# A change to a kernel

A Trainium2 kernel in raw Bass. Each change is traced through the code before it is run; then its result is given, and at the end why.

## The inputs

From the reference program:

~~~python
kernel_name = 'mk_hybrid_d1_jaxref_r8_0067f2'
~~~

The reference program's inputs, by name, type and shape:

~~~text
L0_attn_a_x: float32 [8, 512, 128]
L0_attn_a_w_qkv: float32 [384, 128]
L0_attn_a_w_proj: float32 [128, 128]
L0_attn_a_b_proj: float32 [128]
L0_attn_a_w_dwc: float32 [128, 3]
L0_attn_a_b_dwc: float32 [128]
L0_attn_b_Wr: float32 [128, 128]
L0_attn_b_Wk: float32 [128, 128]
L0_attn_b_Wv: float32 [128, 128]
L0_attn_b_Wo: float32 [128, 128]
L0_attn_b_W1: float32 [512, 128]
L0_attn_b_b1: float32 [512]
L0_attn_b_W2: float32 [128, 512]
L0_attn_b_b2: float32 [128]
L0_attn_b_ln1_g: float32 [128]
L0_attn_b_ln1_b: float32 [128]
L0_attn_b_ln2_g: float32 [128]
L0_attn_b_ln2_b: float32 [128]
L0_ffn_Wg: float32 [128, 8]
L0_ffn_W1: float32 [8, 128, 256]
L0_ffn_W3: float32 [8, 128, 256]
L0_ffn_W2: float32 [8, 256, 128]
~~~

## The kernel

This version passes the check below. Parts that the changes do not touch are left out, as marked.

~~~python
import concourse.bass as bass
from concourse import mybir
from contextlib import ExitStack
from collections import namedtuple
LayerNorm = namedtuple("LayerNorm", "stats mv var rstd has_var has_rstd")
Stages = namedtuple("Stages", "load hand ffn fin scan")
class Steps:
    def __init__(self, eng, sem):
        self.eng, self.sem, self.n, self.base = eng, sem, 0, 0
    def did(self, instruction):
        instruction.then_inc(self.sem, 1)
        self.n += 1
    def settle(self, wait=None):
        if wait:
            wait(self.eng, self.sem, self.base + self.n)
        else:
            self.eng.wait_ge(self.sem, self.base + self.n)
def rounds(eng, steps, start, end, body, each=0):
    before = steps.n
    with eng.Fori(start, end) as i:
# ... lines 21 to 24 left out
def peeled(eng, steps, start, end, body):
    before = steps.n
    body(start)
    rounds(eng, steps, start + 1, end, body, steps.n - before)
def is_first(i):
    return isinstance(i, int) and i == 0
def build_program(nc, dram):
# ... lines 32 to 38 left out
    x_in_dram, out_dram = dram["x"], dram["out"]
    B, N, C = x_in_dram.shape
    P = 128
    TILES = N // P
    E, _, HID = dram["W1"].shape
    CHUNKS = HID // P
    F = dram["lif_w1"].shape[1]
# ... lines 46 to 51 left out
    SUBS = N // STEPS
    PER = 4
    COLS = (3 + FCH + 1) * B
    CA, CB, CC = 0, 3 * B, (3 + FCH) * B
    LAG_B, LAG_C, LAG_G = 2, 4, 5
    ctx = ExitStack()
    with ctx:
        def sb(name, shape, dt=fp32):
            return ctx.enter_context(nc.sbuf_tensor(name, shape, dt))
        def sem(name):
            return ctx.enter_context(nc.semaphore(name))
# ... lines 63 to 69 stand in the diff
        qkv_w = sb("qkv_w", [P, 3 * C])
        proj_w = sb("proj_w", [P, C])
        rkv_w = sb("rkv_w", [P, 3, C])
        wo_w = sb("wo_w", [P, C])
        lif1_w = sb("lif1_w", [P, F])
        lif2_f = sb("lif2_f", [P, FCH, C])
        lif2_rest = sb("lif2_rest", [P, FCH, C])
        lif2_part = sb("lif2_part", [P, 3, FCH, C], bf16)
        ident = sb("ident", [P, P])
        head_mask = sb("head_mask", [P, P])
        expert_no = sb("expert_no", [P, E])
        cols = sb("cols", [P, FCH + 7])
        half_b1 = sb("half_b1", [P, FCH])
        half_b2 = sb("half_b2", [P, 1])
        centre_w = sb("centre_w", [P, 1])
        proj_b = sb("proj_b", [P, C])
        ln2_g = sb("ln2_g", [P, C])
        ln2_b = sb("ln2_b", [P, C])
        minus_half = sb("minus_half", [P, TILES])
        B1, B2, LN1G, LN1B, DW, DWB = 0, FCH, FCH + 1, FCH + 2, FCH + 3, FCH + 6
        res = sb("res", [P, TILES, C])
        resn = sb("resn", [P, TILES, C])
# ... lines 92 to 98 stand in the diff
        scores = sb("scores", [P, TILES, E])
        best = sb("best", [P, TILES, 8])
        best_no = sb("best_no", [P, TILES, 8], u32)
        best_nof = sb("best_nof", [P, TILES, TOP])
        lead = sb("lead", [P, TILES])
        lead_tanh = sb("lead_tanh", [P, TILES])
        top_w = sb("top_w", [P, TOP, TILES])
        pick = sb("pick", [P, TOP, TILES, E])
        comb = sb("comb", [P, TILES, E])
        def ln_set(name, n):
            return LayerNorm(stats=sb(name + "_stats", [P, n, 6]), mv=sb(name + "_mv", [P, n, 2]),
                             var=sb(name + "_var", [P, n]), rstd=sb(name + "_rstd", [P, n]),
                             has_var=sem(name + "_has_var"), has_rstd=sem(name + "_has_rstd"))
# ... lines 112 to 120 left out
        xnT = sb("xnT", [P, N])
# ... lines 122 to 128 left out
        qT = sb("qT", [P, N])
        z_inv = sb("z_inv", [P, N])
        att = sb("att", [P, N + 2])
        conv = sb("conv", [P, N])
# ... lines 133 to 136 left out
        z_ring = sb("z_ring", [P, PER, C])
        x2_ring = sb("x2_ring", [P, PER, C])
        x1T_ring = sb("x1T_ring", [P, PER, P])
# ... lines 140 to 146 left out
        x1n = sb("x1n", [P, C])
        s1 = sb("s1", [P, FCH, P], bf16)
        gT = sb("gT", [P, P])
        g_tok = sb("g_tok", [P, C])
        g_n = sb("g_n", [P, C])
        g_s = sb("g_s", [P, C])
        def bank(name):
            return ctx.enter_context(nc.psum_tensor(name, [P, 512], fp32))
        up_banks = [[bank("up_a1"), bank("up_a3")], [bank("up_b1"), bank("up_b3")]]
        down_bank = bank("down_bank")
# ... lines 157 to 163 stand in the diff
            z_done x2_stored z_stored
            zT_ps zT_done rkv_ps in_a y_done wo_ps x1p_done x1n_done x1T_ps x1T_done lif1_ps in_b
            s1_done lif2_ps in_c g_done g_ps g_copied g_normed x3_done x3n_done
            lif_steps dve_steps act_steps pool_steps out_stored""".split()
# ... lines 168 to 173 stand in the diff
            return t[bass.ds(b, 1)].rearrange("o (j p) c -> p (o j) c", p=P)
# ... lines 175 to 180 stand in the diff
                eng.wait_ge(s.zeros, 1)
            eng.wait_ge(which, count)
        def first_half(lead_in, slot, end, expert, closing, rest, loop):
            for a, c in ((0, None), (1, 0)):
                for k in range(E):
                    slot(k, a, c)
                    if c == 0:
                        lead_in(k)
                end(a, c, lambda: None)
            def batch(b):
# ... lines 191 to 208 left out
        def spiking_block(eng, steps, sub, prepare, experts, finish):
            sub(-1, PER - 1, -1, stages(-1), None)
            sub(0, 0, -1, stages(0), None)
            def group(j, mixed=True, last=False):
                m = B - 2 + j
                for i in range(PER):
                    t = j * PER + 1 + i
                    if last:
                        for e in (2 * i, 2 * i + 1):
                            experts(m, e)
                    else:
                        sub(t, (1 + i) % PER, j, stages(t), (m, 2 * i) if mixed else None)
# ... lines 221 to 224 left out
            full = (SUBS - 2) // PER
            peeled(eng, steps, 2, full, group)
# ... lines 227 to 230 left out
        def _(sp):
            for dst, src in ((ident[:], dram["ident"]), (head_mask[:], dram["head_mask"]),
                             (expert_no[:], dram["expert_no"]), (cols[:], dram["cols"]),
                             (proj_b[:], dram["b_proj"].partition_broadcast(P)),
                             (ln2_g[:], dram["ln2_g"].partition_broadcast(P)),
                             (ln2_b[:], dram["ln2_b"].partition_broadcast(P)),
                             (qkv_w[:], dram["qkv_w"])):
                sp.dma_start(dst, src).then_inc(s.load_c, 16)
            def load_x(b):
                if not is_first(b):
                    sp.wait_ge(s.xn_done, b)
                    sp.wait_ge(s.xb_done, b)
                sp.dma_start(x_tok[:], rows_of_batch(x_in_dram, b)).then_inc(s.x_loaded, 16)
# ... lines 244 to 257 stand in the diff
                sp.dma_start(rows_of_batch(z_dram, b), z_tok[:]).then_inc(s.z_stored, 16)
            load_x(1)
            load_x(2)
            def batch(b):
                store_x2(b)
                store_z(b)
                load_x(b + 4)
            load_x(3)
            batch(0)
            with sp.Fori(1, B - 4) as b:
# ... lines 268 to 271 left out
            sp.wait_ge(s.x2_stored, 16 * B)
            sp.wait_ge(s.z_stored, 16 * B)
            def by_time(t, c):
                return t[:, bass.ds(c * STEPS, STEPS), :]
            def tile(t):
                return t
            def load_z(c, slot):
                if not isinstance(c, int) or c >= PER:
                    sp.wait_ge(s.x1p_done, c - PER + 1)
                sp.dma_start(tile(z_ring[:, slot]), by_time(z_dram, c)).then_inc(z_loaded[slot], 16)
            def load_x2(c, slot):
                if not isinstance(c, int) or c >= PER:
# ... lines 284 to 290 stand in the diff
                load_z(c, c)
            for c in range(PER):
                load_x2(c, c)
            def group(j):
                if not (isinstance(j, int) and j < 4):
                    store_out(j - 4)
                for q in range(PER):
                    load_z(j * PER + q, q)
                    if not (isinstance(j, int) and j < 2):
                        load_x2((j - 1) * PER + q, q)
            for j in range(1, 4):
                group(j)
            with sp.Fori(4, GROUPS) as j:
                group(j)
            store_out(GROUPS - 4)
            for q in range(PER):
                load_x2((GROUPS - 1) * PER + q, q)
            for k in range(GROUPS - 3, GROUPS):
                store_out(k)
            sp.wait_ge(s.out_stored, 16 * SUBS)
# ... lines 311 to 320 stand in the diff
                        pe.wait_ge(s.gated, m * 2 * E + 2 * e + c - 1)
                    for k in range(2):
                        lo = k * HID + c * P
                        three(up_banks[c][k][:, 0:N], experts_hi[:, e, lo:lo + P], experts_lo[:, e, lo:lo + P],
# ... lines 325 to 337 stand in the diff
                for j in range(TILES):
                    last = nc.tensor.transpose(side2[:, j * P:(j + 1) * P], resn[:, j], ident[:])
                last.then_inc(s.xT_ps, 1)
            def router(m):
                pe.wait_ge(s.lo_done, m + 1)
                for j in range(TILES):
                    t = slice(j * P, (j + 1) * P)
                    last = three(side0[:, j * E:(j + 1) * E], x_hi[:, t], x_lo[:, t], gate_hi[:], gate_lo[:])
                last.then_inc(s.router_ps, 1)
            def t_x(b):
                pe.wait_ge(s.xn_done, b + 1)
                if not is_first(b):
# ... lines 350 to 353 left out
            def qkv(b, tiles):
                pe.wait_ge(s.xnT_done, b + 1)
                for j in tiles:
                    if j >= 2:
                        pe.wait_ge(s.qkv_out, b * TILES + j - 1)
                    elif j == 1 and not is_first(b):
                        pe.wait_ge(s.att_done, b)
                    mm((side1, side2)[j % 2][:, 0:3 * C], xnT[:, j * P:(j + 1) * P], qkv_w[:],
                       start=True, stop=True).then_inc(s.qkv_ps, 1)
            def kv(b):
                pe.wait_ge(s.qk_done, b + 1)
                for j in range(TILES):
                    k_tile = qk[:, j, HEADS:2 * HEADS].rearrange("p h d -> p (h d)")
                    last = mm(side0[:, 0:C + 1], k_tile, v_one[:, j], start=(j == 0), stop=(j == TILES - 1))
                last.then_inc(s.kv_ps, 1)
                if not is_first(b):
                    pe.wait_ge(s.res_done, b)
# ... lines 371 to 374 left out
            def attend(b):
                pe.wait_ge(s.kv_masked, b + 1)
                pe.wait_ge(s.qT_done, b + 1)
                if not is_first(b):
                    pe.wait_ge(s.scores_done, b)
                mm(side0[:, 0:N], ks_m[:], qT[:], start=True, stop=True)
                mm(side2[:, 0:N], kv_m[:], qT[:], start=True, stop=True).then_inc(s.att_ps, 1)
            def project(b, following):
# ... lines 383 to 385 left out
                for j in range(TILES):
                    last = mm(side1[:, j * C:(j + 1) * C], conv[:, j * P:(j + 1) * P], proj_w[:],
# ... lines 388 to 426 left out
            def t_z(t, q, j):
                place = (q + 1) % PER
# ... lines 429 to 437 left out
            def rkv(t, on):
# ... lines 439 to 441 left out
                for k in range(3):
                    last = mm(side0[:, k * P:(k + 1) * P], rkv_w[:, k], zT[:], start=True, stop=True)
                last.then_inc(s.rkv_ps, 1)
            def wo(t):
# ... lines 446 to 448 left out
                mm(side1[:, 0:C], y_fm[:], wo_w[:], start=True, stop=True).then_inc(s.wo_ps, 1)
# ... lines 450 to 452 left out
            def lif1(t, q, on):
# ... lines 454 to 458 left out
                for k in range(FCH):
                    last = mm(side2[:, k * P:(k + 1) * P], lif1_w[:, k * P:(k + 1) * P], x1T_ring[:, (q - 1) % PER],
                              start=True, stop=True)
                last.then_inc(s.lif1_ps, 1)
            def lif2(t):
# ... lines 464 to 467 left out
                for k in range(FCH):
                    for part in range(3):
                        last = mm(side2[:, 0:P], lif2_part[:, 2 - part, k], s1[:, k],
                                  start=(k == 0 and part == 0), stop=(k == FCH - 1 and part == 2))
                last.then_inc(s.lif2_ps, 1)
            def sub(t, q, j, on, experts):
                if q == 1 or (isinstance(t, int) and t < 0):
                    pe.wait_ge(s.scores_done, B if isinstance(t, int) and t < PER else B - 1 + j)
                if experts:
                    m, e = experts
# ... lines 478 to 480 left out
                if experts and e:
# ... lines 482 to 490 left out
                if experts:
# ... lines 492 to 494 left out
                if experts:
# ... lines 496 to 498 left out
                if experts:
                    down(m, e, range(TILES // 2, TILES))
            def prepare(m, j):
                t = j * PER + PER
# ... lines 503 to 506 left out
            def finish(m, coming, mixed):
                if mixed:
                    down(m, E - 1)
                if coming is not None:
                    t = (coming - B + 1) * PER + PER
# ... lines 512 to 514 left out
            def experts(m, e):
                up(m, e)
                if e:
                    down(m, e - 1)
            spiking_block(pe, Steps(pe, None), sub, prepare, experts, finish)
        @block.scalar
        def _(act):
            st = Steps(act, s.act_steps)
            activation = nc.scalar.activation
            def silus(m, e):
                for c in range(CHUNKS):
                    act.wait_ge(s.up_ready, m * 4 * E + 4 * e + 2 * c + 1)
# ... lines 527 to 536 stand in the diff
                    last = activation(weighted[:, e % 2, j], down_bank[:, j * C:(j + 1) * C], ACT.Copy,
                                      scale=comb[:, j, e:e + 1])
                last.then_inc(s.y_weighted, 1)
            def router_hi(m):
                act.wait_ge(s.xT_ps, m + 1)
                activation(x_hi[:], side2[:, 0:N], ACT.Copy).then_inc(s.hi_done, 1)
            def top_weights(m):
                act.wait_ge(s.lead_done, m + 1)
                activation(lead_tanh[:], lead[:], ACT.Tanh, scale=0.5).then_inc(s.tanh_done, 1)
                act.wait_ge(s.tanh_done, m + 1)
                for k in range(TOP):
                    last = activation(top_w[:, k], lead_tanh[:], ACT.Copy, scale=0.5 - k, bias=0.5)
                last.then_inc(s.top_done, 1)
            def copy_xT(b):
                act.wait_ge(s.xnT_ps, b + 1)
                activation(xnT[:], side0[:, 0:N], ACT.Copy).then_inc(s.xnT_done, 1)
            def copy_qkv(b, tiles):
                if not is_first(b):
                    act.wait_ge(s.qT_ps, b)
                for j in tiles:
# ... lines 557 to 559 left out
                    activation(v_one[:, j, 0:C], ps[:, 2 * C:3 * C], ACT.Copy).then_inc(s.qkv_out, 1)
            def copy_qT(b):
                act.wait_ge(s.qT_ps, b + 1)
                activation(qT[:], side1[:, 0:N], ACT.Copy).then_inc(s.qT_done, 1)
            def conv_centre(b):
                act.wait_ge(s.att_done, b + 1)
                activation(conv[:], att[:, 1:N + 1], ACT.Identity, scale=centre_w[:, 0:1],
                           bias=cols[:, DWB:DWB + 1]).then_inc(s.conv_mid, 1)
            act.wait_ge(s.load_c, 16 * LOADS_C)
            activation(half_b1[:], cols[:, B1:B1 + FCH], ACT.Copy, scale=HALF)
            activation(half_b2[:], cols[:, B2:B2 + 1], ACT.Copy, scale=HALF)
            st.did(activation(centre_w[:], cols[:, DW + 1:DW + 2], ACT.Copy, bias=1.0))
# ... lines 572 to 574 left out
                    copy_xT(a)
                if k == 2 and a is not None:
                    copy_qkv(a, (0, 1))
                if k == 3 and a is not None:
                    copy_qkv(a, (2, 3))
            def end(a, c, closing):
                if a is not None:
                    copy_qT(a)
                if c is not None:
                    router_hi(c)
# ... lines 585 to 592 stand in the diff
                    top_weights(b)
                beside()
            def lead_in(k):
                if k == 1:
                    conv_centre(0)
                if k == 3:
# ... lines 599 to 604 stand in the diff
                    batch(b)
            first_half(lead_in, slot, end, expert, lambda b: weigh(b, E - 1), lambda b, e: None, loop)
            def fill(t, q, first, n, src, **how):
                if not (isinstance(t, int) and t < 1):
                    act.wait_ge(s.lif_steps, t * 2 * STEPS)
                dst = lif_in[:, (q + 1) % 2, first:first + n].rearrange("p a t -> p (a t)")
                return activation(dst, src, ACT.Identity, scale=HALF, **how)
# ... lines 612 to 630 stand in the diff
                if experts:
                    silus(m, e + 1)
                if on.hand:
# ... lines 634 to 639 stand in the diff
                    act.wait_ge(s.lif1_ps, t)
                    for k in range(FCH):
                        last = fill(t, q, CB + k * B, B, side2[:, k * P:(k + 1) * P], bias=half_b1[:, k:k + 1])
                    last.then_inc(s.in_b, 1)
                if experts:
# ... lines 645 to 651 stand in the diff
            spiking_block(act, Steps(act, None), sub, lambda m, j: router_hi(m), experts,
                          lambda m, coming, mixed: weigh(m, E - 1) if mixed else None)
        @block.gpsimd
        def _(pool):
            st = Steps(pool, s.pool_steps)
            g = nc.gpsimd
            g.memset(minus_half[:], -0.5)
            g.memset(v_one[:, :, C:C + 1], 1.0)
            g.memset(att[:, 0:1], 0.0)
            g.memset(att[:, N + 1:N + 2], 0.0)
            g.memset(lif_in[:], 0.0)
            g.memset(lif_v[:], 0.0)
            g.memset(h_decay[:], DECAY)
            st.did(g.memset(h_out[:], 0.0))
            st.settle()
            g.memset(h_decay[:, :, 0:1], 0.0).then_inc(s.zeros, 1)
            def rstd(ln, k):
                wait_apart(pool, ln.has_var, k + 1)
                st.did(g.tensor_scalar(ln.var[:], ln.mv[:, :, 1], LN_EPS, None, ALU.add))
# ... lines 671 to 687 stand in the diff
                        pool.wait_ge(s.x2_stored, 16 * m)
                        pool.wait_ge(s.z_done, m)
                    elif not phase1 and isinstance(m, int) and m == B:
                        pool.wait_ge(s.x2_stored, 16 * B)
                        pool.wait_ge(s.z_done, B)
                    elif not phase1:
                        pool.wait_ge(s.out_stored, (m - B) * 16 * PER)
                g.tensor_tensor((moe_out if last else acc)[:], acc[:], weighted[:, e % 2], ALU.add)\
                 .then_inc(s.added, 1)
            def add_bias(b):
                pool.wait_ge(s.x_loaded, 16 * (b + 1))
                if not is_first(b):
                    pool.wait_ge(s.res_done, b)
# ... lines 701 to 703 left out
            def cube(b):
                pool.wait_ge(s.qk_first, b + 1)
                st.did(g.tensor_tensor(qk2[:], qk[:], qk[:], ALU.mult))
                st.settle()
                g.tensor_tensor(qk2[:], qk2[:], qk[:], ALU.mult).then_inc(s.cubed, 1)
            def slot(k, a, c):
                if k == 0 and a is not None:
                    rstd(ln_x, a)
                if k == 4 and a is not None:
                    cube(a)
                if k == 5 and c is not None:
                    rstd(ln_r, c)
# ... lines 716 to 724 stand in the diff
                if e == 0 and not is_first(b):
                    rstd(ln_z, b - 1)
            pool.wait_ge(s.load_c, 16 * LOADS_C)
            first_half(lambda k: None, slot, lambda a, c, closing: closing(), expert,
                       lambda b: add(b, E - 1, True), rest,
                       lambda start, last, batch: rounds(pool, st, start, last, batch, 4))
            rstd(ln_z, B - 1)
# ... lines 732 to 739 stand in the diff
                    c = t - LAG_G
                    place = (q - LAG_G) % PER
                    rstd(ln_g, c)
                    pool.wait_ge(s.g_normed, c + 1)
                    st.did(g.tensor_tensor(g_s[:], g_n[:], ln2_g[:], ALU.mult))
                    st.settle()
# ... lines 746 to 762 stand in the diff
                    add(m, E - 1, False)
            spiking_block(pool, st, sub, lambda m, j: None, sums, finish)
        @block.vector
        def _(dve):
            st = Steps(dve, s.dve_steps)
            v = nc.vector
# ... lines 769 to 775 stand in the diff
                    gate_product(m, e, c)
            def stats(ln, src, n):
                for j in range(n):
                    ins = v.bn_stats(ln.stats[:, j], src(j))
                st.did(ins)
                st.settle(wait_apart)
                for j in range(n):
                    ins = v.bn_aggr(ln.mv[:, j], ln.stats[:, j])
                ins.then_inc(ln.has_var, 1)
            def normalise(ln, k, dst, src, n, done):
                dve.wait_ge(ln.has_rstd, k + 1)
                for j in range(n):
                    ins = v.tensor_scalar(dst(j), src(j), ln.mv[:, j, 0:1], ln.rstd[:, j:j + 1],
                                          ALU.subtract, ALU.mult)
                ins.then_inc(done, 1)
            def router_lo(m):
                dve.wait_ge(s.hi_done, m + 1)
                v.tensor_tensor(x_lo[:], side2[:, 0:N], x_hi[:].bitcast(fp32), ALU.subtract).then_inc(s.lo_done, 1)
            def copy_scores(m):
# ... lines 795 to 800 stand in the diff
                    for j in range(TILES):
                        ins = v.max(best[:, j], scores[:, j])
                    st.did(ins)
                def compare():
                    st.settle()
                    v.tensor_tensor(lead[:], best[:, :, 0], best[:, :, 1], ALU.subtract).then_inc(s.lead_done, 1)
                    for j in range(TILES):
                        ins = v.max_index(best_no[:, j], best[:, j], scores[:, j])
                    st.did(ins)
                def number():
# ... lines 811 to 818 left out
                def weight():
                    dve.wait_ge(s.top_done, m + 1)
                    st.settle()
                    for k in range(TOP):
                        ins = v.tensor_tensor(pick[:, k], pick[:, k],
                                              top_w[:, k].unsqueeze(2).to_broadcast([P, TILES, E]), ALU.mult)
# ... lines 825 to 835 left out
            def norm_x2(b):
                if not is_first(b):
# ... lines 838 to 851 left out
            def qk_norm(b):
                st.settle()
                v.tensor_tensor(merge(qk), merge(qk), inv(), ALU.mult).then_inc(s.qk_first, 1)
# ... lines 855 to 859 left out
            def cube_norm(b):
                dve.wait_ge(s.cubes_inverse, b + 1)
                v.tensor_tensor(merge(qk), merge(qk2), inv(), ALU.mult).then_inc(s.qk_done, 1)
            def mask_kv(b):
                dve.wait_ge(s.kv_ps, b + 1)
                if not is_first(b):
                    dve.wait_ge(s.att_ps, b)
                v.tensor_tensor(kv_m[:], side0[:, 0:C], head_mask[:], ALU.mult)
                v.tensor_scalar(ks_m[:], head_mask[:], side0[:, C:C + 1], None, ALU.mult).then_inc(s.kv_masked, 1)
            def add_to_z(b):
                dve.wait_ge(s.att_ps, b + 1)
                v.tensor_scalar(z_inv[:], side0[:, 0:N], ATT_EPS, None, ALU.add).then_inc(s.z_added, 1)
# ... lines 872 to 874 left out
            def attended(b):
                dve.wait_ge(s.z_inverse, b + 1)
                v.tensor_tensor(att[:, 1:N + 1], side2[:, 0:N], z_inv[:], ALU.mult).then_inc(s.att_done, 1)
            def conv_sides(b):
                dve.wait_ge(s.conv_mid, b + 1)
                st.did(v.scalar_tensor_tensor(conv[:], att[:, 0:N], cols[:, DW:DW + 1], conv[:], ALU.mult, ALU.add))
                st.settle()
                v.scalar_tensor_tensor(conv[:], att[:, 2:N + 2], cols[:, DW + 2:DW + 3], conv[:], ALU.mult, ALU.add)\
                 .then_inc(s.conv_done, 1)
            def residual(b):
# ... lines 885 to 891 stand in the diff
                stats(ln_r, lambda j: res[:, j], TILES)
            def norm_res(b):
                if not is_first(b):
# ... lines 895 to 901 stand in the diff
                    dve.wait_ge(s.z_stored, 16 * b)
                normalise(ln_z, b, lambda j: z_tok[:, j], lambda j: moe_out[:, j], TILES, s.z_done)
            def in_lead(c):
                return c is None or is_first(c)
            def slot(k, a, c):
                if k == 0:
                    if c is not None:
                        add_to_z(c)
                    if a is not None:
                        norm_x(a)
# ... lines 912 to 938 left out
                    router_lo(c)
                closing()
                if c is not None:
                    copy_scores(c)
            def expert(b, e, beside):
                if not (isinstance(b, int) and b + 2 >= B):
                    if e == 1:
                        norm_x2(b + 2)
                    if e == E - 1:
                        cube_norm(b + 2)
# ... lines 949 to 954 stand in the diff
                    if e == 0:
                        norm_out_stats(b - 1)
                    if e == 2:
                        norm_out(b - 1)
            def lead_in(k):
                if k != 5:
# ... lines 961 to 966 stand in the diff
                st.settle()
                st.did(v.tensor_tensor(lif2_rest[:], lif2_f[:], lif2_part[:, 0], ALU.subtract))
                st.settle()
                st.did(v.tensor_copy(lif2_part[:, 1], lif2_rest[:]))
                st.settle()
                st.did(v.tensor_tensor(lif2_rest[:], lif2_rest[:], lif2_part[:, 1], ALU.subtract))
                st.settle()
                v.tensor_copy(lif2_part[:, 2], lif2_rest[:]).then_inc(s.lo_split, 1)
            dve.wait_ge(s.zeros, 1)
            dve.wait_ge(s.load_c, 16 * LOADS_C)
# ... lines 977 to 980 left out
            def sub(t, q, j, on, experts):
# ... lines 982 to 985 left out
                if experts:
                    m, e = experts
# ... lines 988 to 990 left out
                def spikes_kv():
                    st.settle()
                    st.did(v.scalar_tensor_tensor(kv_in[:, :, 1:], old[:, B:2 * B], V_TH, v_spike[:],
                                                  ALU.is_ge, ALU.mult))
                def scan_h():
                    st.settle()
                    st.did(v.tensor_tensor_scan(h_out[:].rearrange("p b t -> p (b t)"),
                                                h_decay[:].rearrange("p b t -> p (b t)"),
                                                kv_in[:].rearrange("p b t -> p (b t)"), 0.0, ALU.mult, ALU.add))
                def gate_h():
# ... lines 1001 to 1003 left out
                    v.scalar_tensor_tensor(y_fm[:].rearrange("p (b t) -> p b t", b=B), old[:, 0:B], V_TH,
                                           h_out[:, :, 1:], ALU.is_ge, ALU.mult).then_inc(s.y_done, 1)
# ... lines 1006 to 1011 left out
                def final_sum():
                    if not (isinstance(t, int) and t < LAG_G + 1):
                        dve.wait_ge(s.g_ps, t - LAG_G)
                    v.scalar_tensor_tensor(gT[:], old[:, CC:CC + B].rearrange("p a t -> p (a t)"), V_TH,
                                           x1T_ring[:, (q - LAG_G) % PER], ALU.is_ge, ALU.add).then_inc(s.g_done, 1)
                def x1_sum():
                    dve.wait_ge(s.wo_ps, t)
                    v.tensor_tensor(x1p[:], side1[:, 0:C], z_ring[:, (q - 1) % PER], ALU.add).then_inc(s.x1p_done, 1)
# ... lines 1020 to 1035 left out
                def m_stats():
                    dve.wait_ge(s.x3_done, t - LAG_G + 1)
                    st.did(v.bn_stats(ln_m.stats[:, 0], res[:, (q - LAG_G) % PER]))
# ... lines 1039 to 1041 left out
                def m_norm():
                    place = (q - LAG_G) % PER
                    normalise(ln_m, t - LAG_G, lambda j: resn[:, place], lambda j: res[:, place], 1, s.x3n_done)
                fill = []
                def at(slot, *ops):
                    fill.append((slot, ops))
                if on.fin:
                    at(0, final_sum)
                if on.hand:
                    at(1, carry_in)
                    at(2, spikes_kv)
                    at(3, scan_h)
                    at(4, gate_h)
                if on.ffn:
                    at(5, ffn_spikes)
                if experts:
                    at(6, lambda: gate_product(m, e, 0))
                    at(7, lambda: gate_product(m, e, 1))
                if on.hand:
                    at(8, x1_sum)
                    at(9, x1_stats)
                    at(10, x1_aggr)
                if on.fin:
                    at(11, g_stats)
                    at(12, g_aggr)
                if on.hand:
                    at(14, x1_norm)
                if on.fin:
                    at(16, g_norm)
                if experts and not e:
# ... lines 1072 to 1077 stand in the diff
                    at(22, m_stats)
                    at(23, m_aggr)
                    at(27, m_norm)
                def side(slot):
                    for when, ops in fill:
                        if when == slot:
                            for op in ops:
                                op()
                if on.load or on.hand:
                    dve.wait_ge(s.in_a, upto(t + 1))
# ... lines 1088 to 1091 left out
                for i in range(STEPS):
                    if on.scan:
                        if not (i == 0 and is_first(t)):
                            dve.wait_ge(s.lif_steps, t * 2 * STEPS + 2 * i)
                        v.scalar_tensor_tensor(now[:, :, i], lif_v[:], HALF, source[:, :, i], ALU.mult, ALU.add)\
                         .then_inc(s.lif_steps, 1)
                    side(2 * i)
                    if on.scan:
                        dve.wait_ge(s.lif_steps, t * 2 * STEPS + 2 * i + 1)
                        v.scalar_tensor_tensor(lif_v[:], now[:, :, i], V_TH, now[:, :, i], ALU.is_lt, ALU.mult)\
                         .then_inc(s.lif_steps, 1)
# ... lines 1103 to 1108 stand in the diff
                if coming is not None:
                    copy_scores(coming)
            spiking_block(dve, st, sub, lambda m, j: router_lo(m), experts_alone, finish)
    return nc
def kernel(**inputs):
    import numpy as np
    import concourse.bacc as bacc
    from concourse.bass_utils import run_bass_kernel_spmd
    a, b, f = "L0_attn_a_", "L0_attn_b_", "L0_ffn_"
    given = {k: np.asarray(v) for k, v in inputs.items()}
# ... lines 1119 to 1121 left out
    arrays = {
# ... lines 1123 to 1131 left out
        "lif_w2": given[b + "W2"].T,
# ... lines 1133 to 1137 left out
        "W2": given[f + "W2"],
# ... lines 1139 to 1147 left out
    dram, feeds = {}, {}
    for name, value in arrays.items():
        dram[name] = nc.dram_tensor(f"in_{name}", value.shape, mybir.dt.from_np(value.dtype),
                                    kind="ExternalInput").ap()
        feeds[f"in_{name}"] = value
    dram["out"] = nc.dram_tensor("out_x", arrays["x"].shape, mybir.dt.float32, kind="ExternalOutput").ap()
    build_program(nc, dram)
    done = run_bass_kernel_spmd(nc, [feeds], core_ids=[0])
    return done.results[0]["out_x"]
~~~

## The check

Each version is built for the chip and then run in the instruction-level simulator with its race detector on. The run must end, and the outputs must be finite and agree with the reference within bounds. A version can fail by a data race, a semaphore race, a deadlock, NaN or inf, wrong values, a read of memory that it has not written, or a refusal by the build. The simulator fills memory that was never written with NaN and refuses most reads of bytes that still belong to an earlier tile. The race detector takes semaphore waits and drains, with what follows from them, as order. Queue order serves between TensorE's matmuls and transposes, except in the row-tile case below; on another engine it does not order a compute instruction's write after an earlier compute instruction's read, whatever the distance. It also counts as data races, when nothing orders them, two engines on one PSUM bank and 32-partition quadrant, reads included; two matmuls from different row tiles of one tiling mode into one bank and quadrant; and two Pool instructions in which different Q7 cores both read or both write the same 16 partitions, the cores being counted from each operand's start partition. A wait on an engine's compute instruction covers its earlier compute instructions. Most reads of SBUF or PSUM bytes last written under another tensor's name are refused, padding included.

## Change 1, to the kernel above

~~~diff
--- before.py
+++ after.py
@@ -63,7 +63,9 @@
         experts_f = sb("experts_f", [P, E, 2 * HID])
         experts_hi = sb("experts_hi", [P, E, 2 * HID], fp32r)
         experts_lo = sb("experts_lo", [P, E, 2 * HID], fp32r)
-        down_w = sb("down_w", [P, E, CHUNKS, C])
+        down_f = sb("down_f", [P, E, CHUNKS, C])
+        down_hi = sb("down_hi", [P, E, CHUNKS, C], fp32r)
+        down_lo = sb("down_lo", [P, E, CHUNKS, C], fp32r)
         gate_f = sb("gate_f", [P, E])
         gate_hi = sb("gate_hi", [P, E], fp32r)
         gate_lo = sb("gate_lo", [P, E], fp32r)
@@ -92,7 +94,9 @@
         x_hi = sb("x_hi", [P, N], fp32r)
         x_lo = sb("x_lo", [P, N], fp32r)
         silu = sb("silu", [P, CHUNKS, N])
-        hidden = sb("hidden", [P, 2, CHUNKS, N])
+        hidden = sb("hidden", [P, CHUNKS, N])
+        hid_hi = sb("hid_hi", [P, 2, CHUNKS, N], fp32r)
+        hid_lo = sb("hid_lo", [P, 2, CHUNKS, N], fp32r)
         weighted = sb("weighted", [P, 2, TILES, C])
         acc = sb("acc", [P, TILES, C])
         moe_out = sb("moe_out", [P, TILES, C])
@@ -157,7 +161,7 @@
         side0, side1, side2 = bank("side0"), bank("side1"), bank("side2")
         signals = """
             load_w load_c x_loaded zeros hi_split lo_split
-            up_ready silu_done gated down_ready y_weighted added
+            up_ready silu_done gated hid_hi_done down_ready y_weighted sum_started added
             xT_ps hi_done lo_done router_ps scores_done lead_done tanh_done top_done comb_done
             xn_done xnT_ps xnT_done qkv_ps qkv_out qk_first cubed cubes_summed cubes_inverse qk_done kv_ps kv_masked qT_ps qT_done
             att_ps z_added z_inverse att_done conv_mid conv_done proj_ps xb_done res_done resn_done
@@ -168,6 +172,7 @@
         s = namedtuple("Signals", signals)(*[sem(n) for n in signals])
         z_loaded = [sem(f"z_loaded{q}") for q in range(PER)]
         x2_loaded = [sem(f"x2_loaded{q}") for q in range(PER)]
+        hid_split = [sem(f"hid_split{c}") for c in range(CHUNKS)]
         x2_dram = nc.dram_tensor("x2_scratch", (B, N, C), fp32, kind="Internal").ap()
         z_dram = nc.dram_tensor("z_scratch", (B, N, C), fp32, kind="Internal").ap()
         def rows_of_batch(t, b):
@@ -175,6 +180,12 @@
         block = ctx.enter_context(nc.Block())
         LOADS_W, LOADS_C = 11, 8
         GROUPS = SUBS // PER
+        def split_rest(eng, engine, m, e, c):
+            eng.wait_ge(s.hid_hi_done, m * 2 * E + 2 * e + c + 1)
+            engine.tensor_tensor(hid_lo[:, e % 2, c], hidden[:, c], hid_hi[:, e % 2, c].bitcast(fp32),
+                                 ALU.subtract).then_inc(hid_split[c], 1)
+        def vector_splits(e, c):
+            return e % 2 == 0 and c == CHUNKS - 1
         def wait_apart(eng, which, count):
             if not isinstance(count, int):
                 count = eng.to_reg(count)
@@ -244,14 +255,14 @@
             load_x(0)
             for dst, src in ((experts_f[:, :, 0:HID], dram["W1"].rearrange("e d h -> d e h")),
                              (experts_f[:, :, HID:], dram["W3"].rearrange("e d h -> d e h")),
-                             (down_w[:], dram["W2"].rearrange("e (k p) d -> p e k d", p=P)),
+                             (down_f[:], dram["W2"].rearrange("e (k p) d -> p e k d", p=P)),
                              (gate_f[:], dram["Wg"]), (proj_w[:], dram["proj_w"]),
                              (rkv_w[:, 0], dram["wr"]), (rkv_w[:, 1], dram["wk"]), (rkv_w[:, 2], dram["wv"]),
                              (wo_w[:], dram["wo"]), (lif1_w[:], dram["lif_w1"]),
                              (lif2_f[:], dram["lif_w2"].rearrange("(k p) d -> p k d", p=P))):
                 sp.dma_start(dst, src).then_inc(s.load_w, 16)
             def store_x2(b):
-                sp.wait_ge(s.added, b * (E + 1) + E + 1)
+                sp.wait_ge(s.added, (b + 1) * E)
                 sp.dma_start(rows_of_batch(x2_dram, b), moe_out[:]).then_inc(s.x2_stored, 16)
             def store_z(b):
                 sp.wait_ge(s.z_done, b + 1)
@@ -284,7 +295,7 @@
                     sp.wait_ge(s.x3_done, c - PER + 1)
                 sp.dma_start(tile(x2_ring[:, slot]), by_time(x2_dram, c)).then_inc(x2_loaded[slot], 16)
             def store_out(k):
-                sp.wait_ge(s.added, (B + k) * (E + 1) + E + 1)
+                sp.wait_ge(s.added, (B + k + 1) * E)
                 for q in range(PER):
                     sp.dma_start(by_time(out_dram, k * PER + q), tile(moe_out[:, q])).then_inc(s.out_stored, 16)
             for c in range(PER):
@@ -311,10 +322,10 @@
         @block.tensor
         def _(pe):
             mm = nc.tensor.matmul
-            def three(out, w_hi, w_lo, m_hi, m_lo):
-                mm(out, w_lo, m_hi, start=True, stop=False)
+            def three(out, w_hi, w_lo, m_hi, m_lo, start=True, stop=True):
+                mm(out, w_lo, m_hi, start=start, stop=False)
                 mm(out, w_hi, m_lo, start=False, stop=False)
-                return mm(out, w_hi, m_hi, start=False, stop=True)
+                return mm(out, w_hi, m_hi, start=False, stop=stop)
             def up(m, e, chunks=range(CHUNKS)):
                 for c in chunks:
                     if not (is_first(m) and e == 0):
@@ -325,13 +336,15 @@
                               x_hi[:], x_lo[:]).then_inc(s.up_ready, 1)
             def down(m, e, tiles=range(TILES)):
                 if tiles[0] == 0:
-                    pe.wait_ge(s.gated, m * 2 * E + 2 * e + 2)
+                    for c in range(CHUNKS):
+                        pe.wait_ge(hid_split[c], m * E + e + 1)
                     if not (is_first(m) and e == 0):
                         pe.wait_ge(s.y_weighted, m * E + e)
                 for j in tiles:
                     for c in range(CHUNKS):
-                        last = mm(down_bank[:, j * C:(j + 1) * C], hidden[:, e % 2, c, j * P:(j + 1) * P],
-                                  down_w[:, e, c], start=(c == 0), stop=(c == CHUNKS - 1))
+                        t = slice(j * P, (j + 1) * P)
+                        last = three(down_bank[:, j * C:(j + 1) * C], hid_hi[:, e % 2, c, t], hid_lo[:, e % 2, c, t],
+                                     down_hi[:, e, c], down_lo[:, e, c], start=(c == 0), stop=(c == CHUNKS - 1))
                 if tiles[-1] == TILES - 1:
                     last.then_inc(s.down_ready, 1)
             def router_in(m):
@@ -527,10 +540,24 @@
                     if not (is_first(m) and e == 0):
                         act.wait_ge(s.gated, m * 2 * E + 2 * e + c - 1)
                     activation(silu[:, c], up_banks[c][0][:, 0:N], ACT.Silu).then_inc(s.silu_done, 1)
+            def hidden_hi(m, e):
+                for c in range(CHUNKS):
+                    act.wait_ge(s.gated, m * 2 * E + 2 * e + c + 1)
+                    if not (is_first(m) and e < 2):
+                        act.wait_ge(s.down_ready, m * E + e - 1)
+                    activation(hid_hi[:, e % 2, c], hidden[:, c], ACT.Copy).then_inc(s.hid_hi_done, 1)
+            def start_sum(m, phase1):
+                if phase1:
+                    act.wait_ge(s.res_done, m + 1)
+                else:
+                    act.wait_ge(s.x3_done, (m - B + 1) * PER)
+                if not is_first(m):
+                    act.wait_ge(s.added, m * E)
+                activation(acc[:], res[:], ACT.Copy).then_inc(s.sum_started, 1)
             def weigh(m, e):
                 act.wait_ge(s.down_ready, m * E + e + 1)
                 if not (is_first(m) and e < 2):
-                    act.wait_ge(s.added, m * (E + 1) + (e - 1 if e < 2 else e))
+                    act.wait_ge(s.added, m * E + e - 1)
                 if e == 0:
                     act.wait_ge(s.comb_done, m + 1)
                 for j in range(TILES):
@@ -585,8 +612,11 @@
                 closing()
             def expert(b, e, beside):
                 silus(b, e)
+                hidden_hi(b, e)
                 if e:
                     weigh(b, e - 1)
+                else:
+                    start_sum(b, True)
                 if e == 2 and not (isinstance(b, int) and b + 1 >= B):
                     conv_centre(b + 1)
                 if e == 0:
@@ -599,6 +629,7 @@
                     act.wait_ge(s.load_w, 16 * LOADS_W)
                     for e in range(E):
                         activation(experts_hi[:, e], experts_f[:, e], ACT.Copy)
+                        activation(down_hi[:, e], down_f[:, e], ACT.Copy)
                     activation(gate_hi[:], gate_f[:], ACT.Copy).then_inc(s.hi_split, 1)
             def loop(start, last, batch):
                 with act.Fori(start, last) as b:
@@ -612,19 +643,23 @@
             def sub(t, q, j, on, experts):
                 if experts:
                     m, e = experts
+                    if e == 0:
+                        start_sum(m, False)
                     silus(m, e)
                 if on.fin:
                     act.wait_ge(s.g_ps, t - LAG_G + 1)
                 if on.load:
                     act.wait_ge(s.zT_ps, t + 2)
                     activation(zT[:], side0[:, 0:P], ACT.Copy).then_inc(s.zT_done, 1)
-                if experts and e:
-                    weigh(m, e - 1)
                 if on.fin:
                     activation(g_tok[:], side0[:, P:2 * P], ACT.Copy).then_inc(s.g_copied, 1)
+                if experts:
+                    hidden_hi(m, e)
                 if on.ffn:
                     act.wait_ge(s.lif2_ps, t - 2)
                     fill(t, q, CC, B, side2[:, 0:P], bias=half_b2[:, 0:1]).then_inc(s.in_c, 1)
+                if experts and e:
+                    weigh(m, e - 1)
                 if on.load:
                     act.wait_ge(s.rkv_ps, t + 2)
                     fill(t, q, CA, 3 * B, side0[:, 0:3 * P]).then_inc(s.in_a, 1)
@@ -634,6 +669,8 @@
                     act.wait_ge(s.x1T_ps, t)
                     activation(x1T_ring[:, (q - 1) % PER], side1[:, 0:P], ACT.Identity, scale=cols[:, LN1G:LN1G + 1],
                                bias=cols[:, LN1B:LN1B + 1]).then_inc(s.x1T_done, 1)
+                if experts:
+                    hidden_hi(m, e + 1)
                 if experts and not e:
                     top_weights(m)
                 if on.hand:
@@ -645,7 +682,9 @@
                     weigh(m, e)
             def experts(m, e):
                 silus(m, e)
+                hidden_hi(m, e)
                 if e == 0:
+                    start_sum(m, False)
                     top_weights(m)
                 else:
                     weigh(m, e - 1)
@@ -671,17 +710,16 @@
                 st.settle()
                 n = ln.var.shape[1]
                 g.tensor_tensor(ln.rstd[:], ln.var[:], minus_half[:, 0:n], ALU.pow).then_inc(ln.has_rstd, 1)
-            def start_sum(m, phase1):
-                if phase1:
-                    pool.wait_ge(s.res_done, m + 1)
-                else:
-                    pool.wait_ge(s.x3_done, (m - B + 1) * PER)
-                if not is_first(m):
-                    wait_apart(pool, s.added, m * (E + 1))
-                g.tensor_copy(acc[:], res[:]).then_inc(s.added, 1)
+            def splits(m, e):
+                for c in range(CHUNKS):
+                    if not vector_splits(e, c):
+                        split_rest(pool, g, m, e, c)
             def add(m, e, phase1):
                 pool.wait_ge(s.y_weighted, m * E + e + 1)
-                pool.wait_ge(s.added, m * (E + 1) + 1 + e)
+                if e == 0:
+                    pool.wait_ge(s.sum_started, m + 1)
+                else:
+                    pool.wait_ge(s.added, m * E + e)
                 last = e == E - 1
                 if last:
                     if phase1 and not is_first(m):
@@ -716,9 +754,8 @@
                 if k == 6 and a is not None:
                     add_bias(a)
             def expert(b, e, beside):
-                if e == 0:
-                    start_sum(b, True)
-                else:
+                splits(b, e)
+                if e:
                     add(b, e - 1, True)
                 beside()
             def rest(b, e):
@@ -732,8 +769,7 @@
             def sub(t, q, j, on, experts):
                 if experts:
                     m, e = experts
-                    if e == 0:
-                        start_sum(m, False)
+                    splits(m, e)
                 if on.hand:
                     rstd(ln_a, t - 1)
                 if on.fin:
@@ -746,17 +782,20 @@
                     st.did(g.tensor_tensor(g_s[:], g_s[:], ln2_b[:], ALU.add))
                     st.settle()
                     pool.wait_ge(x2_loaded[place], 16 * j)
+                    if experts:
+                        pool.wait_ge(s.sum_started, m + 1)
                     g.tensor_tensor(res[:, place], g_s[:], x2_ring[:, place], ALU.add).then_inc(s.x3_done, 1)
                 if experts and e:
                     add(m, e - 1, False)
+                if experts:
+                    splits(m, e + 1)
                 if on.fin:
                     rstd(ln_m, c)
                 if experts:
                     add(m, e, False)
             def sums(m, e):
-                if e == 0:
-                    start_sum(m, False)
-                else:
+                splits(m, e)
+                if e:
                     add(m, e - 1, False)
             def finish(m, coming, mixed):
                 if mixed:
@@ -769,7 +808,9 @@
             def gate_product(m, e, c):
                 dve.wait_ge(s.silu_done, m * 2 * E + 2 * e + c + 1)
                 dve.wait_ge(s.up_ready, m * 4 * E + 4 * e + 2 * c + 2)
-                v.tensor_tensor(hidden[:, e % 2, c], silu[:, c], up_banks[c][1][:, 0:N], ALU.mult)\
+                if not (is_first(m) and e == 0):
+                    dve.wait_ge(hid_split[c], m * E + e)
+                v.tensor_tensor(hidden[:, c], silu[:, c], up_banks[c][1][:, 0:N], ALU.mult)\
                  .then_inc(s.gated, 1)
             def gate_products(m, e):
                 for c in range(CHUNKS):
@@ -795,6 +836,10 @@
                 dve.wait_ge(s.router_ps, m + 1)
                 v.tensor_copy(scores[:].rearrange("p j e -> p (j e)"), side0[:, 0:TILES * E])\
                  .then_inc(s.scores_done, 1)
+            def splits(m, e):
+                for c in range(CHUNKS):
+                    if vector_splits(e, c):
+                        split_rest(dve, v, m, e, c)
             def route_steps(m):
                 def find():
                     wait_apart(dve, s.scores_done, m + 1)
@@ -885,7 +930,7 @@
                 dve.wait_ge(s.proj_ps, b + 1)
                 dve.wait_ge(s.xb_done, b + 1)
                 if not is_first(b):
-                    dve.wait_ge(s.added, (b - 1) * (E + 1) + 1)
+                    dve.wait_ge(s.sum_started, b)
                 v.tensor_tensor(res[:].rearrange("p j c -> p (j c)"), side1[:, 0:N],
                                 x_plus_b[:].rearrange("p j c -> p (j c)"), ALU.add).then_inc(s.res_done, 1)
                 dve.wait_ge(s.res_done, b + 1)
@@ -895,7 +940,7 @@
                     dve.wait_ge(s.xT_ps, b)
                 normalise(ln_r, b, lambda j: resn[:, j], lambda j: res[:, j], TILES, s.resn_done)
             def norm_out_stats(b):
-                dve.wait_ge(s.added, b * (E + 1) + E + 1)
+                dve.wait_ge(s.added, (b + 1) * E)
                 stats(ln_z, lambda j: moe_out[:, j], TILES)
             def norm_out(b):
                 if not is_first(b):
@@ -949,6 +994,7 @@
                 gate_products(b, e)
                 if e == 0:
                     route(b)
+                splits(b, e)
                 beside()
             def rest(b, e):
                 if not is_first(b):
@@ -961,6 +1007,7 @@
                     return
                 dve.wait_ge(s.hi_split, 1)
                 v.tensor_tensor(experts_lo[:], experts_f[:], experts_hi[:].bitcast(fp32), ALU.subtract)
+                v.tensor_tensor(down_lo[:], down_f[:], down_hi[:].bitcast(fp32), ALU.subtract)
                 v.tensor_tensor(gate_lo[:], gate_f[:], gate_hi[:].bitcast(fp32), ALU.subtract)\
                  .then_inc(s.lo_split, 1)
                 st.did(v.tensor_copy(lif2_part[:, 0], lif2_f[:]))
@@ -1072,6 +1119,7 @@
                     for n, step in enumerate(route_steps(m)):
                         at(15 + 2 * n, step)
                 if experts:
+                    at(12, lambda: splits(m, e))
                     at(20, lambda: gate_product(m, e + 1, 0))
                     at(24, lambda: gate_product(m, e + 1, 1))
                 if on.fin:
@@ -1103,6 +1151,7 @@
                     side(2 * i + 1)
             def experts_alone(m, e):
                 gate_products(m, e)
+                splits(m, e)
                 if e == 0:
                     route(m)
             def finish(m, coming, mixed):
~~~

### Trace

1. Hunks in order.
- `down_w` becomes `down_f`, `down_hi`, `down_lo`.
- `hidden` loses its two slots; `hid_hi` and `hid_lo` get slots `e % 2`.
- New semaphores are `hid_hi_done`, `sum_started` and `hid_split[c]`.
- Helpers `split_rest` and `vector_splits` are added.
- The SP load goes to `down_f`; the store waits on `added` are recounted to E per batch.
- `three` gains `start`/`stop`; `down` uses three fp32r matmuls per chunk into `down_bank` and waits on `hid_split`.
- ACT gains `hidden_hi` and `start_sum`; `weigh` is recounted. In `sub`, `weigh(m, e - 1)` moves after the in_c fill and `hidden_hi(m, e + 1)` goes in front of `top_weights(m)`.
- Pool loses `start_sum` and gains `splits`; its write of `res` gets a wait.
- DVE `gate_product` waits on `hid_split[c]`; DVE makes the even-e, last-chunk split, at slot 12 in `sub`; `down_lo` is computed at the start.

2. Sizes. `up_banks` has two entries, so CHUNKS = 2. A group runs experts 2i and 2i+1 for four i, so E = 8. One bank holds N = 512 columns, so TILES = 4 if P = 128. Growth is 16 KiB for the down weights (if C = 128) and 12 KiB for `hidden` (4 + 8 + 8 against 8). The full total needs left-out declarations and cannot be formed. The visible large buffers (48 KiB for the experts, 24 for down, about 40 for the MoE tiles) leave ample room under the roughly 208 KiB the Trainium skill gives in its SBUF page.

3. `hidden`, now single. Can gate (m,e,c) overwrite data still being read? It waits `hid_split[c] >= m*E + e`, so split (m,e-1,c) is finished. That split waited for `hid_hi_done >= m*2*E + 2*(e-1) + c + 1`, so the ACT read is finished too. For m=0, e=1, c=0: the wait is 1, and the split of e=0 gives 1. Closed.

4. `hid_hi`/`hid_lo` slots. `hidden_hi` for m=0, e=2 waits `down_ready >= 1`, the down of e=0. For m=1, e=0 it waits 7, the down of (0,6), the same slot. The split follows `hid_hi_done`, so `hid_lo` is covered by the same wait. Closed.

5. `hid_split[1]` is raised by DVE at even e and by Pool at odd e. Could the increments swap? Split e+1 needs `hid_hi_done` of e+1, which needs `gated` of e+1, which waits `hid_split[1] >= m*E + e + 1`. They are chained, so no semaphore race.

6. `down`: each tile j starts with `start=True` at c=0 and ends with c=1. The groups in `down_bank` follow one another, so clearing the bits of the whole bank never hits an open group. The fp32r operands are written as fp32r tiles by ACT, DVE and Pool, all SBUF. `down_hi` is written before `hi_split`, `down_lo` before `lo_split`; PE's wait on the latter stands in left-out lines and already guards `experts_lo`. Closed as far as printed.

7. `added` counts. One increment per add gives E per batch. `weigh` e waits `m*E + e - 1`, which is add e-2, the reader of its slot. `store_x2` waits `(b+1)*E`. `add` at e=0 waits `sum_started >= m+1`, and `start_sum` waits `added >= m*E`, so `acc` is not overwritten early. Closed.

8. `res`. `residual(b)` waits `sum_started >= b`, which is the sum of b-1. In the spiking half, t=9 (j=2, m=B) writes place 0 for c=4 after `sum_started >= B+1`, while ACT's `start_sum(B)` waits `x3_done >= 4`, met by t=5..8. At t=13 the numbers are B+2 and 8. The writes at t=5..8 have no experts if group 1 is unmixed, but Pool itself passed `sum_started >= B` in `add(B-1, 0)`. Closed.

9. First half, e=0. ACT: `silus`, `hidden_hi`, `start_sum`, later `top_weights`. DVE: `gate_products(b, 0)`, `route(b)`, then `splits`. Both gate products come before `route`, so `hidden_hi` can finish before `route` needs `top_done`. No cycle. `experts_alone` against ACT `experts` has the same order and closes likewise.

10. ACT's `sub` has `weigh(m, e-1)` after the wait on `lif2_ps`. PE's down of e needs that weigh. Whether PE issues `lif2` ahead of down e stands in left-out lines 482 to 498, so no verdict rests on it.

11. ACT's `sub` at e=0: `silus(m, e + 1)`, the x1T copy, then
`hidden_hi(m, e + 1)`
and only then
`if experts and not e: top_weights(m)`.
`hidden_hi(m, 1)` waits at c=1 for `gated >= 16m + 4`. Which DVE slot gives the fourth increment? `at(24, lambda: gate_product(m, e + 1, 1))`: slots 6, 7 and 20 give 16m+1 to 16m+3, slot 24 gives 16m+4.

12. Does DVE need `top_weights` before slot 24? The steps are placed by `at(15 + 2 * n, step)`: `find` 15, `compare` 17, `number` 19, then `weight`, which begins `dve.wait_ge(s.top_done, m + 1)`. Directly after `number`, `weight` is at 21. Lines 811 to 818 hold the body of `number` and perhaps one more step between (number conversion, then comparison into `pick`), which makes it 23. Only two further whole steps in those eight lines would put it at 25, past the gate product. That is unlikely, since `number`'s own body must fit there as well.

13. With `weight` at 21 or 23, for m = B at t = 9: DVE stands at `top_done >= B+1`. That is raised only by ACT's `top_weights(B)`, queued behind `hidden_hi(B, 1)`, which waits `gated >= 16B + 4`. That increment is DVE's slot 24, later in DVE's in-order stream. Could an earlier batch's count meet either wait? `top_done` is B after the first half, and `gated` is 16B + 3 after slot 20. Neither wait can be met. Before the change `top_weights` followed only the silus and the x1T copy, so the circle was absent.

14. The slot 12 split waits for `hid_hi_done` of (m,e,1), whose gate is slot 7. That is before 12, so this part is sound; only the e+1 part closes a circle.

15. Weighing. The buffers and counts close, and the first half appears to run through. In the first mixed sub with e = 0, ACT and DVE wait for each other on every schedule, provided that `weight` sits before slot 24. The remaining doubt is the number of route steps hidden in lines 811 to 818. The forecast is a deadlock.

Verdict before the run: it deadlocks (chance of passing: 12 in 100).

### Result

The version deadlocked.

~~~text
DeadlockException: Deadlock detected!
simulate(): machine quiescent with 20 timeline(s) still parked — deadlock:
  Core 0: ACT waits for DVE, DVE waits for ACT.
  The program has branches, so an instruction said to be still to come may never run.
  Core 0: ACT is stuck at I-5569 (EventSemaphore, just before kernel.py:548): gated (Sem120) is 131 and must be >= 132. DVE I-9649 (TensorTensor, kernel.py:813) would add 1, but com
~~~

## Trying a fix

Steps 11 to 13 found this fault: ACT's `hidden_hi(m, e + 1)` has `gated` at 131 and needs 132, which is 16m + 4 for m = 8. The message is cut before DVE's wait, likely `top_done`. A repair must issue `top_weights(m)` before that wait.

~~~diff
--- before.py
+++ after.py
@@ -670,8 +670,8 @@
                     activation(x1T_ring[:, (q - 1) % PER], side1[:, 0:P], ACT.Identity, scale=cols[:, LN1G:LN1G + 1],
                                bias=cols[:, LN1B:LN1B + 1]).then_inc(s.x1T_done, 1)
-                if experts:
-                    hidden_hi(m, e + 1)
                 if experts and not e:
                     top_weights(m)
+                if experts:
+                    hidden_hi(m, e + 1)
                 if on.hand:
                     act.wait_ge(s.lif1_ps, t)
~~~

`top_weights(m)` needs only `lead_done`, raised by `compare` in slot 17, so `weight` can pass and slot 24 can raise `gated` to 132. The `hidden_hi` wait is then met, and the Pool and PE users of that split follow. No count or buffer changes. The open risk is step 10: for e > 0, `weigh(m, e - 1)` now follows the wait on `lif2_ps`, and PE's order there is left out. A pass is likely. Chance of passing: 87 in 100.

The patched version passed the check.

The run confirms that the swap ends the deadlock and that step 10's order completes in the simulator; the patched version was not run on a chip. The patch cures the fault. It gives up starting `hidden_hi(m, 1)` ahead of `top_weights(m)`. "must issue" is too strong: DVE's slot 24 gate product could move ahead of `weight` instead, untested. "needs only `lead_done`" omits its own `tanh_done`.

## Why change 1 failed

Two in-order instruction streams must not wait crosswise, each for what stands behind the other's wait; the rule comes from the code. Before the change, the second `silus` call, ahead of `top_weights(m)`, needed no gate product later than slot 7. The Trainium skill's page on debugging hangs lists unsatisfiable semaphore waits as a cause of hangs, so a chip would hang too (not run).

The trace in hindsight. Steps 11 to 13 decided it. Step 13 has one false phrase, "`top_weights` followed only the silus and the x1T copy": the `zT` and `g_tok` copies and the in_c and in_a fills also stood ahead of it. None of them needs slot 24, so the circle was absent before the change all the same. Step 9 is false where it gives `experts_alone` "the same order": there `splits(m, e)` comes before `route(m)`, while `expert` has `route(b)` first. It still closes, since ACT's `experts` issues `hidden_hi(m, e)` before `top_weights(m)`, and on DVE both gate products come before `splits` and `route`.

Step 12 placed `weight` at 21 or 23 partly by a guess about left-out lines; the stop in the first run fits that placing. Step 2 rested on inferred sizes, and step 10 left PE's order open. The patched version's pass shows that the tensors fit and that PE's order completes in the simulator, since the patch alters neither.

To carry over. When a wait on another engine's later product is placed ahead of work on an in-order queue, list what that queued work releases, and check whether the other engine needs it, directly or through further engines, before the product's slot.
